# A change to a kernel

A Trainium2 kernel in Tile for eight cores. Each change is traced through the code before it is run; then its result is given, and at the end why.

## The inputs

From the reference program:

~~~python
kernel_name = 'mk_adaln_ffn_d1_seqx_r8_67c5cd'
~~~

The reference program's inputs, by name, type and shape, before any split over the cores:

~~~text
x: bfloat16 [64, 32, 512]
cond_512: bfloat16 [64, 64]
L0_cond_weights: bfloat16 [4, 32, 32, 3]
L0_cond_biases: bfloat16 [4, 32]
L0_cond_mod_w: bfloat16 [4, 32, 64]
L0_cond_mod_b: bfloat16 [4, 32]
L0_ffn_lora_A: bfloat16 [8, 16, 512]
L0_ffn_lora_B: bfloat16 [8, 512, 16]
L0_ffn_W: bfloat16 [512, 512]
L0_ffn_bias: bfloat16 [512]
L0_ffn_lora_weights: bfloat16 [8]
~~~

## The kernel

This version passes the check below.

~~~python
import numpy as np
import ml_dtypes
from concourse import mybir
from concourse.libnrt import (TRN2_NUM_CORES_PER_NODE, PhysicalAddress,
                              get_dma_mask_from_physical, logical_to_physical_core_id)
BF = mybir.dt.bfloat16
F32 = mybir.dt.float32
NODE = TRN2_NUM_CORES_PER_NODE
ALU = mybir.AluOpType
ACTF = mybir.ActivationFunctionType
EPS = 1e-8 * 288.0
BLUR = (0.125, 0.375, 0.375, 0.125)
def input_shard_spec():
    sh = ("core_a", "core_b", "hbm")
    return {"x": (sh, None, None), "cond_512": (sh, None)}
def bc(ap, axis, n):
    v = ap.unsqueeze(axis)
    shape = list(v.shape)
    shape[axis] = n
    return v.broadcast_to(shape)
def _consts():
    e32 = np.eye(32)
    ca = np.zeros((4, 32, 9, 32))
    for m in range(8):
        for k in range(3):
            if 0 <= m - k < 4:
                ca[k, :, m, :] = BLUR[m - k] * e32
    cu = np.zeros((4, 32, 5, 4, 32))
    for a in range(4):
        p, o = ((1, 0), (0, 1), (1, 1), (0, 2))[a]
        for i in range(3):
            for k in range(3):
                j = k - p - 1 + 2 * i
                if 0 <= j < 4:
                    cu[k, :, i + o, a, :] = 2 * BLUR[j] * e32
    sel = np.zeros((96, 3, 128))
    delta = np.zeros((96, 8))
    for s in range(8):
        for t in range(3):
            sel[t * 8 + s, 0, t] = 1
            sel[40 + t * 8 + s, 1, 125 + t] = 1
        sel[80 + s, 0, 3:] = 1
        sel[80 + s, 1, :125] = 1
        sel[80 + s, 2, :] = 1
    for r in range(88):
        delta[r, r % 8] = 1
    pat = np.zeros((128, 47))
    pat[:, 0:20] = 2.0
    pat[:, 0] = pat[:, 19] = 1.75
    pat[:, 22] = 2.0
    pat[:, 23:39] = 1.0
    pat[:, 41:47] = 1.0
    bfl = ml_dtypes.bfloat16
    early = ca.reshape(128, 288)[:96].astype(bfl)
    mid = np.concatenate([cu.reshape(128, 640), pat], 1)[:96].astype(bfl)
    late = np.concatenate([sel.reshape(96, 384), delta], 1).astype(bfl)
    return early, mid, late
def kernel(tc, ins, outs):
    nc = tc.nc
    x, style, out = ins["x"], ins["cond_512"], outs[0]
    cw, cbias = ins["L0_cond_weights"], ins["L0_cond_biases"]
    mw, mb = ins["L0_cond_mod_w"], ins["L0_cond_mod_b"]
    lA, lB = ins["L0_ffn_lora_A"], ins["L0_ffn_lora_B"]
    W, fbias, lw = ins["L0_ffn_W"], ins["L0_ffn_bias"], ins["L0_ffn_lora_weights"]
    np_early, np_mid, np_late = _consts()
    NE, NM, NL = np_early.shape[1], np_mid.shape[1], np_late.shape[1]
    d_early = nc.inline_tensor(np_early, name="k_early")
    d_mid = nc.inline_tensor(np_mid, name="k_mid")
    d_late = nc.inline_tensor(np_late, name="k_late")
    outr = out.rearrange("(b s) c l -> (s c) b l", s=4)
    V, SC, G, PE, SP = nc.vector, nc.scalar, nc.gpsimd, nc.tensor, nc.sync
    with tc.sbuf_pool(name="sb", bufs=1) as sb, tc.psum_pool(name="ps", bufs=1) as pp:
        ps = [pp.tile([128, 512], F32, name=f"ps{i}") for i in range(8)]
        def T(name, shape, dt=BF):
            return sb.tile(shape, dt, name=name)
        def flat(ap):
            return ap.rearrange("p a s -> p (a s)")
        wl = T("wl", [128, 32, 3])
        mwn = T("mwn", [128, 128])
        styn = T("styn", [128, 128])
        mwT = T("mwT", [65, 4, 4, 32])
        styT = T("styT", [65, 8])
        early = T("early", [96, NE])
        mid = T("mid", [96, NM])
        late = T("late", [96, NL])
        xed = T("xed", [32, 8, 14])
        xst = T("xst", [96, 8, 518])
        wn = T("wn", [128, 4, 512])
        an = T("an", [128, 512])
        bn = T("bn", [128, 8, 4, 16])
        lwc = T("lwc", [128, 1])
        bcol = T("bcol", [32, 4])
        xn = T("xn", [128, 2, 512])
        mine = T("mine", [128, 2, 512])
        identt = T("identt", [128, 128])
        onesq = T("onesq", [128, 128])
        ident = identt[:]
        i32 = identt[0:32, 0:32]
        ca = early[0:96, :]
        cu = mid[0:96, 0:640].rearrange("p (b m) -> p b m", b=5)
        pat1, pat2 = mid[0:32, 640:663], mid[0:32, 663:687]
        epsc = T("epsc", [128, 2], F32)
        r2 = T("r2", [128, 8, 32])
        r0 = T("r0", [128, 7, 32])
        r1 = T("r1", [128, 10, 32])
        xe = T("xe", [128, 16, 8])
        y0 = T("y0", [128, 16, 8])
        zt = T("zt", [128, 24, 8])
        wq = T("wq", [128, 2, 16, 8])
        lmask = T("lmask", [128, 2], F32)
        wt = T("wt", [96, 128])
        wtsq = T("wtsq", [96, 4, 4, 32])
        s32 = T("s32", [128, 4, 8], F32)
        s2 = T("s2", [128, 4, 8])
        sq = T("sq", [128, 4, 8], F32)
        d2 = T("d2", [128, 8], F32)
        g3 = T("g3", [128, 8], F32)
        g2 = T("g2", [128, 8], F32)
        g1 = T("g1", [128, 8], F32)
        sq10 = T("sq10", [128, 8], F32)
        E = T("E", [96, 2, 3, 4, 32])
        As = T("As", [128, 2, 4, 32])
        Ap = T("Ap", [128, 2, 2, 4, 32])
        Bp = T("Bp", [128, 2, 2, 4, 32])
        Dp = T("Dp", [128, 2, 2, 4, 32])
        fw = T("fw", [128, 480])
        fu = T("fu", [128, 288])
        bf32 = T("bf32", [32, 4], F32)
        bq = T("bq", [128, 4, 8])
        sb1 = T("sb1", [32, 8], F32)
        be1 = T("be1", [32, 23, 8], F32)
        bq2 = T("bq2", [128, 24, 8])
        b3p = T("b3p", [128, 12, 8])
        tmp2 = T("tmp2", [32, 23, 8], F32)
        S = T("S", [96, 8, 32])
        fb = T("fb", [128, 512])
        xnb = T("xnb", [128, 2, 512], F32)
        yc = T("yc", [128, 2, 4, 128], F32)
        lw2 = T("lw2", [128, 1], F32)
        FT = T("FT", [128, 4, 512])
        bo = T("bo", [128, 4, 128])
        bT = T("bT", [128, 512])
        q3c = T("q3c", [128, 2], F32)
        d3c = T("d3c", [128, 2], F32)
        yT = T("yT", [128, 2, 4, 128])
        wz = T("wz", [128, 128])
        pw, pq = ps[0], ps[1]
        ch = [ps[2], ps[3]]
        xr = x.rearrange("s c l -> c s l")
        Wr = W.rearrange("(b o) l -> o b l", o=128)
        def rr(t, b, n=4):
            return flat(t[:, b:b + n, :])
        def sc4(g, h, m):
            return bc(bc(g[:, 4 * h:4 * h + 4], 1, m), 3, 32)
        def msv(P, m):
            return P.rearrange("p (m s o) -> p m s o", m=m, s=4)
        def warm(n):
            for _ in range(n):
                PE.matmul(out=ps[7][:, 0:128], lhsT=wz[:], rhs=wz[:], start=True, stop=True)
        def ld_xst(h):
            for j in range(3):
                SP.dma_start(out=xst[32 * j:32 * j + 32, 4 * h:4 * h + 4, 4 - j:516 - j], in_=xr[:, 4 * h:4 * h + 4, :])
        def loads():
            V.memset(wz[:], 0.0)
            V.memset(styn[:], 0.0)
            V.memset(mwn[:, 64:128], 0.0)
            V.memset(onesq[:], 1.0)
            V.memset(epsc[:], EPS)
            V.memset(styT[:], 1.0)
            V.memset(xst[:, :, 0:4], 0.0)
            V.memset(xst[:, :, 514:518], 0.0)
            SP.dma_start(out=mwn[:, 0:64], in_=mw.rearrange("l c d -> (l c) d"))
            SP.dma_start(out=flat(wl[:]), in_=cw.rearrange("l o c k -> (l o) (c k)"))
            SP.dma_start(out=styn[0:8, 0:64], in_=style[:, :])
            SP.dma_start(out=mwT[64:65], in_=bc(mb[:, :].unsqueeze(0), 2, 4))
            SP.dma_start(out=early[:], in_=d_early[:, :])
            SP.dma_start(out=mid[:], in_=d_mid[:, :])
            SP.dma_start(out=bn[:].rearrange("p n q r -> p n (q r)"), in_=lB.rearrange("n (p q) r -> p n (q r)", q=4))
            SP.dma_start(out=wn[:, :, 0:256], in_=Wr[:, :, 0:256])
            SP.dma_start(out=lwc[:], in_=bc(lw[:], 1, 16), allow_slow_non_contiguous=True)
            SP.dma_start(out=an[:], in_=lA.rearrange("n r l -> (n r) l"))
            SP.dma_start(out=wn[:, :, 256:512], in_=Wr[:, :, 256:512])
            ld_xst(0)
            SP.dma_start(out=late[:], in_=d_late[:, :])
            ld_xst(1)
            SP.dma_start(out=fb[:], in_=fbias[:].partition_broadcast(128))
            for b in range(2):
                SP.dma_start(out=xn[:, b], in_=x[4 * b:4 * b + 4].rearrange("s c l -> (s c) l"))
        def early_consts():
            SC.activation(epsc[:, 1:2], epsc[:, 0:1], ACTF.Sqrt)
            G.affine_select(out=identt[:], in_=onesq[:], pattern=[[-1, 128]], compare_op=ALU.is_equal, fill=0.0,
                            base=0, channel_multiplier=1)
            V.memset(r2[:], 0.0)
            V.memset(r0[:], 0.0)
            V.memset(r1[:], 0.0)
            G.dma_start(out=bcol[:], in_=cbias.rearrange("l c -> c l"), allow_slow_non_contiguous=True)
            G.dma_start(out=xed[:, :, 0:7], in_=xr[:, :, 0:7], allow_slow_non_contiguous=True)
            G.dma_start(out=xed[:, :, 7:14], in_=xr[:, :, 505:512], allow_slow_non_contiguous=True)
            for t in (fw, fu, bq, bq2, b3p):
                V.memset(t[:], 0.0)
            V.memset(xe[:], 0.0)
            V.memset(y0[:], 0.0)
            V.memset(zt[:], 0.0)
            V.memset(wq[:], 0.0)
            V.memset(lmask[:, 0:1], 1.0)
            V.memset(lmask[0:3, 0:1], 0.0)
            V.memset(lmask[:, 1:2], 0.0)
            V.memset(lmask[0:125, 1:2], 1.0)
        def style_a():
            for i, P, eng in ((0, ps[1], V.tensor_copy), (1, ps[3], SC.copy)):
                PE.matmul(out=P[:, 0:64], lhsT=mwn[:], rhs=ident[:, 64 * i:64 * i + 64], start=True, stop=True)
                eng(mwT[0:64, 2 * i:2 * i + 2], bc(P[0:64, 0:64].rearrange("p (l c) -> p l c", l=2), 2, 4))
        def style_b():
            PE.matmul(out=ps[2][:, 0:8], lhsT=styn[:], rhs=ident[:, 0:8], start=True, stop=True)
            V.tensor_copy(styT[0:64, :], ps[2][0:64, 0:8])
        def wtrans():
            for k in range(3):
                PE.matmul(out=pw[32 * k:32 * k + 32, 0:128], lhsT=wl[:, :, k], rhs=ident, start=True, stop=True)
            V.tensor_copy(wt[:], pw[0:96, 0:128])
        def wsq():
            wv = bc(wt[:].rearrange("p (l c) -> p l c", l=4), 2, 4)
            V.tensor_tensor(wtsq[:], wv, wv, ALU.mult)
        def r2copy(lo, hi):
            for a in range(lo, hi):
                SC.copy(r2[32 * a:32 * a + 32, a:a + 3, :], wl[64:96].rearrange("p c k -> p k c"))
        def r0copy():
            for a in range(4):
                G.tensor_copy(r0[32 * a:32 * a + 32, a + 1:a + 4, :], wl[0:32].rearrange("p c k -> p k c"))
        def style_s():
            for l in range(4):
                PE.matmul(out=ps[6][:, 160 + 8 * l:168 + 8 * l], lhsT=mwT[:, l].rearrange("p r c -> p (r c)"), rhs=styT[:],
                          start=True, stop=True)
            SC.activation(flat(s2[:]), ps[6][:, 160:192], ACTF.Square)
            SC.copy(flat(s32[:]), ps[6][:, 160:192])
        def demod():
            for l in range(4):
                PE.matmul(out=pq[:, 192 + 8 * l:200 + 8 * l], lhsT=wtsq[:, l].rearrange("p r c -> p (r c)"),
                          rhs=s2[0:96, l, :], start=True, stop=True)
        def sqr():
            SC.activation(flat(sq[:]), pq[:, 192:224], ACTF.Sqrt, bias=epsc[:, 0:1])
        def g21():
            G.tensor_tensor(g2[:], s32[:, 2], s32[:, 1], ALU.mult)
        def sq10mul():
            G.tensor_tensor(sq10[:], sq[:, 1], sq[:, 0], ALU.mult)
        def amat():
            for m in range(2):
                PE.matmul(out=pw[:, 128 + 32 * m:160 + 32 * m], lhsT=ca[:, 128 * m:128 * m + 128],
                          rhs=wt[:, 96:128], start=True, stop=True)
        def r1mat():
            for b in range(5):
                PE.matmul(out=ps[5][:, 32 * b:32 * b + 32], lhsT=cu[:, b, :], rhs=wt[:, 32:64], start=True, stop=True)
        def r1c():
            SC.copy(r1[:, 2:7, :], ps[5][:, 0:160].rearrange("p (b o) -> p b o", b=5))
        def fwl():
            for k in range(3):
                PE.matmul(out=ps[4][0:32, 192 + 64 * k:256 + 64 * k], lhsT=wl[:, :, k],
                          rhs=ident.rearrange("p (l z) -> p l z", l=2)[:, :, 0:32], start=True, stop=True)
        def fwmat():
            for m in range(6):
                PE.matmul(out=ps[4][:, 32 * m:32 * m + 32], lhsT=ca[:, 32 * m:32 * m + 128], rhs=wt[:, 96:128],
                          start=True, stop=True)
        def fwc():
            SC.copy(fw[0:32, 0:384], ps[4][0:32, 0:384])
        def w02(l, k):
            c = 192 + 64 * k + 32 * (l == 2)
            return fw[:, c:c + 128]
        U = {(1, 0): 0, (1, 1): 32, (0, 0): 64, (1, 2): 96, (0, 1): 128, (0, 2): 160}
        def uf(p, i):
            return fu[:, U[p, i]:U[p, i] + 128]
        def fumat():
            c = 320
            for b in range(4):
                lo, hi = (32 if b == 3 else 0), (32 if b == 0 else 64)
                PE.matmul(out=ps[5][:, c:c + hi - lo], lhsT=rr(r1, b + 2), rhs=ident[:, lo:hi], start=True, stop=True)
                c += hi - lo
        def fuc():
            SC.copy(fu[0:32, 0:192], ps[5][0:32, 320:512])
        pa = pw[:, 128:192].rearrange("p (m o) -> p m o", m=2)
        def asmul(h):
            V.tensor_tensor(As[:], bc(pa, 2, 4), sc4(s32[:, 3], h, 2), ALU.mult)
        def apmul(h):
            if h == 0:
                V.tensor_tensor(Ap[:, 0], As[:], sc4(d2, 0, 2), ALU.mult)
            else:
                V.tensor_tensor(Ap[:, h], bc(pa, 2, 4), sc4(g3, h, 2), ALU.mult)
        def g3mul():
            V.tensor_tensor(g3[:], s32[:, 3], d2[:], ALU.mult)
        def d2r():
            V.reciprocal(d2[:], sq[:, 2])
        def g1r():
            V.reciprocal(g1[:], sq10[:])
        def d3r():
            V.reciprocal(d3c[:], q3c[:])
        def bmm(h):
            P, a0, a1 = ch[h], flat(Ap[:, h, 0]), flat(Ap[:, h, 1])
            PE.matmul(out=P[:, 0:128], lhsT=rr(r2, 0), rhs=a0, start=True, stop=True)
            PE.matmul(out=P[:, 128:256], lhsT=rr(r2, 4), rhs=a0, start=True, stop=False)
            PE.matmul(out=P[:, 128:256], lhsT=rr(r2, 0), rhs=a1, start=False, stop=True)
        def bmul(h):
            V.tensor_tensor(Bp[:, h], msv(ch[h][:, 0:256], 2), sc4(g2, h, 2), ALU.mult)
        def dmm(h):
            P, b0, b1 = ch[h], flat(Bp[:, h, 0]), flat(Bp[:, h, 1])
            PE.matmul(out=P[:, 0:128], lhsT=rr(r1, 2), rhs=b0, start=True, stop=False)
            PE.matmul(out=P[:, 0:128], lhsT=rr(r1, 0), rhs=b1, start=False, stop=True)
            PE.matmul(out=P[:, 128:256], lhsT=rr(r1, 6), rhs=b0, start=True, stop=False)
            PE.matmul(out=P[:, 128:256], lhsT=rr(r1, 4), rhs=b1, start=False, stop=True)
        def dmul(h):
            V.tensor_tensor(Dp[:, h], msv(ch[h][:, 0:256], 2), sc4(g1, h, 2), ALU.mult)
        def emm(h):
            P, d0, d1 = ch[h], flat(Dp[:, h, 0]), flat(Dp[:, h, 1])
            PE.matmul(out=P[0:96, 0:128], lhsT=rr(r0, 1, 3), rhs=d0, start=True, stop=True)
            PE.matmul(out=P[0:96, 128:256], lhsT=rr(r0, 4, 3), rhs=d0, start=True, stop=False)
            PE.matmul(out=P[0:96, 128:256], lhsT=rr(r0, 0, 3), rhs=d1, start=False, stop=True)
            PE.matmul(out=P[0:96, 256:384], lhsT=rr(r0, 3, 3), rhs=d1, start=True, stop=True)
        def emul(h):
            V.tensor_tensor(E[:, h], msv(ch[h][0:96, 0:384], 3), sc4(s32[0:96, 0], h, 3), ALU.mult)
        pe, psS = ps[5], ps[5]
        def xemul():
            V.tensor_tensor(xe[0:32, 1:15], xed[:].rearrange("p s q -> p q s"), bc(s32[0:32, 0], 1, 14), ALU.mult)
        def bias_a():
            G.tensor_copy(bf32[:], bcol[:])
        def bqm():
            G.tensor_tensor(bq[0:32], sq[0:32], bc(bf32[:], 2, 8), ALU.mult)
        def y015():
            G.tensor_tensor(y0[0:32, 15, :], bq[0:32, 0], g1[0:32], ALU.mult)
        def sb1m():
            G.tensor_tensor(sb1[:], s32[0:32, 2], bc(bf32[:, 1], 1, 8), ALU.mult)
        def be1m():
            G.tensor_tensor(be1[:], bc(sb1[:], 1, 23), bc(pat1, 2, 8), ALU.mult)
        def bq2m():
            G.tensor_tensor(bq2[0:32], bc(bq[0:32, 2], 1, 24), bc(pat2, 2, 8), ALU.mult)
        def b3pm():
            G.tensor_copy(b3p[0:32], bc(bq[0:32, 3], 1, 12))
        def d3col():
            for q in range(4):
                G.tensor_copy(q3c[32 * q:32 * q + 32], sq[32 * q:32 * q + 32, 3].rearrange("p (h s) -> p h s", h=2)[:, :, q])
        def edge0():
            o = pe[:, 0:96]
            PE.matmul(out=o, lhsT=ident, rhs=bc(bq[:, 0], 1, 12), start=True, stop=False)
            for k in range(3):
                PE.matmul(out=o.rearrange("p (w u s) -> p w u s", w=2, s=8), lhsT=w02(0, k),
                          rhs=xe[:].rearrange("p (w u) s -> p w u s", w=2)[:, :, k:k + 6, :], start=False, stop=(k == 2))
        def e0m():
            V.tensor_tensor(y0[0:32, 1:13], pe[0:32, 0:96].rearrange("p (u s) -> p u s", s=8), bc(g1[0:32], 1, 12), ALU.mult)
        pz = pe[:, 128:128 + 184].rearrange("p (z s) -> p z s", s=8)
        def edge1():
            pz5 = pe[:, 128:128 + 160].rearrange("p (w u q s) -> p w u q s", w=2, u=5, q=2)
            for p in range(2):
                for i in range(3):
                    rhs = y0[:, 0:14].rearrange("p (w u) s -> p w u s", w=2)[:, :, i:i + 5, :]
                    PE.matmul(out=pz5[:, :, :, p, :], lhsT=uf(p, i), rhs=rhs, start=(i == 0), stop=(i == 2))
            for i in range(3):
                PE.matmul(out=pz[:, 20:23], lhsT=uf(0, i), rhs=y0[:, 13:16], start=(i == 0), stop=(i == 2))
        def e1a():
            V.tensor_tensor(tmp2[:], pz[0:32], bc(g2[0:32], 1, 23), ALU.mult)
        def e1b():
            V.tensor_tensor(zt[0:32, 1:24], tmp2[:], be1[:], ALU.add)
        def edge2():
            o = pe[:, 320:512]
            PE.matmul(out=o, lhsT=ident, rhs=flat(bq2[:]), start=True, stop=False)
            for k in range(3):
                rhs = zt[:].rearrange("p (w u) s -> p w u s", w=2)[:, :, k:k + 8, :]
                PE.matmul(out=o[:, 0:128].rearrange("p (w u s) -> p w u s", w=2, s=8), lhsT=w02(2, k), rhs=rhs, start=False, stop=False)
            for k in range(3):
                PE.matmul(out=o[:, 144:192], lhsT=w02(2, k), rhs=bc(zt[:, 23], 1, 6), start=False, stop=(k == 2))
        def e2m():
            V.tensor_tensor(wq[0:32, :, 1:13].rearrange("p q h s -> p h q s"),
                            pe[0:32, 320:512].rearrange("p (h q s) -> p h q s", q=2, s=8),
                            bc(bc(g3[0:32], 1, 2), 1, 12), ALU.mult)
        def edge3():
            PE.matmul(out=psS[0:96, 0:32], lhsT=flat(b3p[:]), rhs=ident[:, 0:32], start=True, stop=False)
            for m in range(6):
                PE.matmul(out=psS[0:96, 0:32], lhsT=flat(wq[:, m % 2, m // 2:m // 2 + 12]), rhs=fw[:, 32 * m:32 * m + 32],
                          start=False, stop=(m == 5))
        def smul():
            V.tensor_tensor(S[:], bc(psS[0:96, 0:32], 1, 8), bc(late[:, 384:392], 2, 32), ALU.mult)
        def lora_a():
            G.tensor_scalar(lw2[:], lwc[:], 2.0, None, ALU.mult)
        def bom():
            V.tensor_copy(bo[:].rearrange("p q (n r) -> p q n r", n=8), bn[:].rearrange("p n q r -> p q n r"))
        def lora():
            for q in range(4):
                PE.matmul(out=ps[1][:].rearrange("p (o q) -> p o q", q=4)[:, :, q], lhsT=bo[:, q], rhs=ident, start=True, stop=True)
        def bTm():
            SC.activation(bT[:], ps[1][:], ACTF.Copy, scale=lw2[:, 0:1])
        FB = (6, 4, 0, 6)
        def ftr(lb):
            pf = ps[FB[lb]]
            for ob in range(4):
                PE.matmul(out=pf[:, 128 * ob:128 * ob + 128], lhsT=wn[:, ob, 128 * lb:128 * lb + 128], rhs=ident,
                          start=(ob == 0), stop=False, skip_group_check=True)
        def flora(lb):
            PE.matmul(out=ps[FB[lb]][:], lhsT=an[:, 128 * lb:128 * lb + 128], rhs=bT[:], start=False, stop=True, skip_group_check=True)
        def fevac(lb, eng=None):
            (eng or SC.copy)(FT[:, lb], ps[FB[lb]][:])
        CB = ((7, 2), (3, 7))
        LB = ((1, 2), (0, 3))
        def conv(h, j):
            P = ps[CB[h][j]]
            for i in range(2):
                lb = LB[j][i]
                for s in range(4):
                    o = P[:, 128 * i + 32 * s:128 * i + 32 * s + 32]
                    for g in range(3):
                        PE.matmul(out=o, lhsT=xst[:, 4 * h + s, 128 * lb + 3 * g:128 * lb + 3 * g + 128],
                                  rhs=E[:, h, g, s, :], start=(i == 0 and s == 0 and g == 0), stop=(g == 2),
                                  skip_group_check=True)
        def sedA():
            for i in range(2):
                PE.matmul(out=ps[1][:, 256 * i:256 * i + 256], lhsT=late[:, 128 * i:128 * i + 128], rhs=flat(S[:]),
                          start=True, stop=True)
        def sedB():
            PE.matmul(out=ps[5][:, 0:256], lhsT=late[:, 256:384], rhs=flat(S[:]), start=True, stop=True)
        def two(t, h, j):
            return t[:, h, 1:3] if j == 0 else t[:, h, 0:4:3]
        def ycopy(h, j):
            P = ps[CB[h][j]]
            src = P[:, 0:256].rearrange("p (b q) -> p b q", b=2)
            if j == 0:
                SC.copy(two(yc, h, 0), src)
            elif h == 0:
                V.tensor_tensor(two(yc, h, 1), src, bc(lmask[:], 2, 128), ALU.mult)
            else:
                for i in range(2):
                    SC.activation(yc[:, h, 3 * i], P[:, 128 * i:128 * i + 128], ACTF.Copy, scale=lmask[:, i:i + 1])
        def yevac(h, j):
            if j == 0:
                add = bc(ps[5][:, 128 * h:128 * h + 128], 1, 2)
            else:
                add = ps[1][:].rearrange("p (i q) -> p i q", i=2)[:, :, 128 * h:128 * h + 128]
            V.tensor_tensor(two(yT, h, j), two(yc, h, j), add, ALU.add)
        PB = ((4, 0), (6, 5))
        def ffn(h, c):
            for lb in (1, 2, 0, 3):
                PE.matmul(out=ps[PB[h][c]][:, 0:256], lhsT=yT[:, h, lb], rhs=FT[:, lb, 256 * c:256 * c + 256],
                          start=(lb == 1), stop=(lb == 3))
        def xnadd(h):
            G.tensor_tensor(xnb[:, h], xn[:, h], fb[:], ALU.add)
        def final(h, c):
            z = slice(256 * c, 256 * c + 256)
            V.scalar_tensor_tensor(mine[:, h, z], ps[PB[h][c]][:, 0:256], d3c[:, h:h + 1], xnb[:, h, z], ALU.mult, ALU.add)
        ET = mybir.EngineType
        with tc.manual_schedule(engines={ET.PE, ET.DVE, ET.Activation, ET.Pool, ET.SP}):
            loads()
            early_consts()
            warm(16)
            style_a()
            warm(2)
            wtrans()
            fwl()
            style_b()
            wsq()
            warm(4)
            style_s()
            r2copy(0, 2)
            bias_a()
            warm(4)
            amat()
            demod()
            sqr()
            asmul(0)
            warm(7)
            g21()
            r0copy()
            r2copy(2, 4)
            d2r()
            fwmat()
            apmul(0)
            r1mat()
            bqm()
            sq10mul()
            g3mul()
            r1c()
            bom()
            bq2m()
            bmm(0)
            apmul(1)
            fwc()
            lora()
            sb1m()
            bmul(0)
            fumat()
            d3col()
            bmm(1)
            xemul()
            fuc()
            ftr(0)
            g1r()
            dmm(0)
            lora_a()
            bmul(1)
            y015()
            edge0()
            bTm()
            be1m()
            d3r()
            ftr(1)
            e0m()
            dmm(1)
            dmul(0)
            b3pm()
            edge1()
            flora(1)
            e1a()
            flora(0)
            fevac(1)
            emm(0)
            e1b()
            ftr(2)
            emul(0)
            flora(2)
            fevac(0)
            edge2()
            dmul(1)
            fevac(2)
            conv(0, 0)
            e2m()
            edge3()
            conv(0, 1)
            ycopy(0, 0)
            smul()
            xnadd(0)
            emm(1)
            ycopy(0, 1)
            ftr(3)
            emul(1)
            flora(3)
            sedB()
            sedA()
            fevac(3)
            xnadd(1)
            yevac(0, 0)
            conv(1, 1)
            yevac(0, 1)
            ffn(0, 0)
            ycopy(1, 1)
            conv(1, 0)
            final(0, 0)
            yevac(1, 1)
            ffn(0, 1)
            ycopy(1, 0)
            yevac(1, 0)
            final(0, 1)
            ffn(1, 0)
            ffn(1, 1)
            final(1, 0)
            final(1, 1)
        recvS = [T(f"recvS{k}", [128, 3, 256]) for k in range(4)]
        recvX = [T(f"recvX{k}", [128, 4, 256]) for k in range(4)]
        allr = [r[:] for r in recvS + recvX]
        with tc.collective(replica_groups=[list(range(8))], shared_outs=allr, sems=8) as cc:
            for arm in tc.SwitchCoreId([mybir.EngineType.Pool], n=NODE):
                log = arm.logical
                rank = log % 8
                flag = arm.node_id_4 & 1
                root = PhysicalAddress.from_phys(logical_to_physical_core_id(log - rank, flag, trn_type="TRN2"))
                mask = get_dma_mask_from_physical(arm.pa.phys, root.phys)
                kw = dict(pid=root.pnc, routing_id=root.rid, dma_engine_mask=mask)
                if rank:
                    for k in range(4):
                        b, c = k // 2, k % 2
                        dst = recvS[k][:, rank - 1] if rank < 4 else recvX[k][:, rank - 4]
                        cc.remote_dma(dst, mine[:, b, 256 * c:256 * c + 256], remote_sem=cc.sems[k if rank < 4 else 4 + k], **kw)
                else:
                    cc.wait_entry_barrier(synchronizes=allr)
                    def total(lo, hi):
                        return sum(bin(get_dma_mask_from_physical(
                            logical_to_physical_core_id(log + r, flag, trn_type="TRN2"), root.phys)).count("1")
                            for r in range(lo, hi))
                    for k in range(4):
                        cc.wait_inc(cc.sems[k], total(1, 4), acquire=[recvS[k][:]])
                        cc.wait_inc(cc.sems[4 + k], total(4, 8), acquire=[recvX[k][:]])
        pid = SP.partition_id()
        with tc.If(pid == 0):
            def st_own(b, c):
                SP.dma_start(out=outr[:, b, 256 * c:256 * c + 256], in_=mine[:, b, 256 * c:256 * c + 256])
            def st_s(k):
                SP.dma_start(out=outr[:, k // 2 + 2:k // 2 + 8:2, 256 * (k % 2):256 * (k % 2) + 256], in_=recvS[k][:])
            def st_x(k):
                SP.dma_start(out=outr[:, k // 2 + 8:16:2, 256 * (k % 2):256 * (k % 2) + 256], in_=recvX[k][:])
            st_own(0, 0)
            st_s(0)
            st_own(0, 1)
            st_x(0)
            st_s(1)
            st_own(1, 0)
            st_x(1)
            st_s(2)
            st_own(1, 1)
            st_x(2)
            st_s(3)
            st_x(3)
~~~

## The check

Each version is built for the chip and then run in the instruction-level simulator with its race detector on. The run must end, and the outputs must be finite and agree with the reference within bounds. A version can fail by a data race, a semaphore race, a deadlock, NaN or inf, wrong values, a read of memory that it has not written, or a refusal by the build. The simulator fills memory that was never written with NaN and refuses most reads of bytes that still belong to an earlier tile. Tile gives a tile its slot at its first write; tiles of one tag take their slots in the order in which the code first writes them, while other ready work may be reordered; a deadlock over slots is found when the kernel is built.

## Change 1, to the kernel above

~~~diff
--- before.py
+++ after.py
@@ -12,7 +12,8 @@
 BLUR = (0.125, 0.375, 0.375, 0.125)
 def input_shard_spec():
     sh = ("core_a", "core_b", "hbm")
-    return {"x": (sh, None, None), "cond_512": (sh, None)}
+    return {"x": (sh, None, None), "cond_512": (sh, None),
+            "L0_ffn_W": (sh, None), "L0_ffn_lora_B": (None, sh, None)}
 def bc(ap, axis, n):
     v = ap.unsqueeze(axis)
     shape = list(v.shape)
@@ -83,9 +84,9 @@
         early = T("early", [96, NE])
         mid = T("mid", [96, NM])
         late = T("late", [96, NL])
-        xed = T("xed", [32, 8, 14])
+        xed = T("xed", [32, 8, 2, 7])
         xst = T("xst", [96, 8, 518])
-        wn = T("wn", [128, 4, 512])
+        wn = T("wn", [128, 512])
         an = T("an", [128, 512])
         bn = T("bn", [128, 8, 4, 16])
         lwc = T("lwc", [128, 1])
@@ -125,21 +126,19 @@
         Dp = T("Dp", [128, 2, 2, 4, 32])
         fw = T("fw", [128, 480])
         fu = T("fu", [128, 288])
-        bf32 = T("bf32", [32, 4], F32)
         bq = T("bq", [128, 4, 8])
         sb1 = T("sb1", [32, 8], F32)
-        be1 = T("be1", [32, 23, 8], F32)
         bq2 = T("bq2", [128, 24, 8])
         b3p = T("b3p", [128, 12, 8])
-        tmp2 = T("tmp2", [32, 23, 8], F32)
         S = T("S", [96, 8, 32])
         fb = T("fb", [128, 512])
         xnb = T("xnb", [128, 2, 512], F32)
         yc = T("yc", [128, 2, 4, 128], F32)
         lw2 = T("lw2", [128, 1], F32)
-        FT = T("FT", [128, 4, 512])
+        FT = T("FT", [128, 8, 4, 64])
+        ftl = T("ftl", [128, 4, 64])
         bo = T("bo", [128, 4, 128])
-        bT = T("bT", [128, 512])
+        bT = T("bT", [128, 64])
         q3c = T("q3c", [128, 2], F32)
         d3c = T("d3c", [128, 2], F32)
         yT = T("yT", [128, 2, 4, 128])
@@ -147,7 +146,6 @@
         pw, pq = ps[0], ps[1]
         ch = [ps[2], ps[3]]
         xr = x.rearrange("s c l -> c s l")
-        Wr = W.rearrange("(b o) l -> o b l", o=128)
         def rr(t, b, n=4):
             return flat(t[:, b:b + n, :])
         def sc4(g, h, m):
@@ -166,6 +164,8 @@
             V.memset(mwn[:, 64:128], 0.0)
             V.memset(onesq[:], 1.0)
             V.memset(epsc[:], EPS)
+            V.memset(wn[64:128], 0.0)
+            V.memset(bn[:], 0.0)
             V.memset(styT[:], 1.0)
             V.memset(xst[:, :, 0:4], 0.0)
             V.memset(xst[:, :, 514:518], 0.0)
@@ -175,17 +175,15 @@
             SP.dma_start(out=mwT[64:65], in_=bc(mb[:, :].unsqueeze(0), 2, 4))
             SP.dma_start(out=early[:], in_=d_early[:, :])
             SP.dma_start(out=mid[:], in_=d_mid[:, :])
-            SP.dma_start(out=bn[:].rearrange("p n q r -> p n (q r)"), in_=lB.rearrange("n (p q) r -> p n (q r)", q=4))
-            SP.dma_start(out=wn[:, :, 0:256], in_=Wr[:, :, 0:256])
-            SP.dma_start(out=lwc[:], in_=bc(lw[:], 1, 16), allow_slow_non_contiguous=True)
+            SP.dma_start(out=wn[0:64], in_=W[:, :])
+            SP.dma_start(out=bn[0:16].rearrange("p n q r -> p n (q r)"), in_=lB.rearrange("n (p q) r -> p n (q r)", q=4))
             SP.dma_start(out=an[:], in_=lA.rearrange("n r l -> (n r) l"))
-            SP.dma_start(out=wn[:, :, 256:512], in_=Wr[:, :, 256:512])
+            SP.dma_start(out=fb[:], in_=fbias[:].partition_broadcast(128))
+            SP.dma_start(out=xn[:, 0], in_=x[0:4].rearrange("s c l -> (s c) l"))
             ld_xst(0)
             SP.dma_start(out=late[:], in_=d_late[:, :])
+            SP.dma_start(out=xn[:, 1], in_=x[4:8].rearrange("s c l -> (s c) l"))
             ld_xst(1)
-            SP.dma_start(out=fb[:], in_=fbias[:].partition_broadcast(128))
-            for b in range(2):
-                SP.dma_start(out=xn[:, b], in_=x[4 * b:4 * b + 4].rearrange("s c l -> (s c) l"))
         def early_consts():
             SC.activation(epsc[:, 1:2], epsc[:, 0:1], ACTF.Sqrt)
             G.affine_select(out=identt[:], in_=onesq[:], pattern=[[-1, 128]], compare_op=ALU.is_equal, fill=0.0,
@@ -193,9 +191,10 @@
             V.memset(r2[:], 0.0)
             V.memset(r0[:], 0.0)
             V.memset(r1[:], 0.0)
+            G.dma_start(out=xed[:, :, 0], in_=xr[:, :, 0:7], allow_slow_non_contiguous=True)
+            G.dma_start(out=xed[:, :, 1], in_=xr[:, :, 505:512], allow_slow_non_contiguous=True)
             G.dma_start(out=bcol[:], in_=cbias.rearrange("l c -> c l"), allow_slow_non_contiguous=True)
-            G.dma_start(out=xed[:, :, 0:7], in_=xr[:, :, 0:7], allow_slow_non_contiguous=True)
-            G.dma_start(out=xed[:, :, 7:14], in_=xr[:, :, 505:512], allow_slow_non_contiguous=True)
+            G.dma_start(out=lwc[:], in_=bc(lw[:], 1, 16), allow_slow_non_contiguous=True)
             for t in (fw, fu, bq, bq2, b3p):
                 V.memset(t[:], 0.0)
             V.memset(xe[:], 0.0)
@@ -252,15 +251,16 @@
         def r1c():
             SC.copy(r1[:, 2:7, :], ps[5][:, 0:160].rearrange("p (b o) -> p b o", b=5))
         def fwl():
-            for k in range(3):
-                PE.matmul(out=ps[4][0:32, 192 + 64 * k:256 + 64 * k], lhsT=wl[:, :, k],
-                          rhs=ident.rearrange("p (l z) -> p l z", l=2)[:, :, 0:32], start=True, stop=True)
+            for j in range(2):
+                for k in range(3):
+                    PE.matmul(out=ps[4][32 * j:32 * j + 32, 192 + 64 * k:256 + 64 * k], lhsT=wl[:, :, k],
+                              rhs=ident.rearrange("p (l z) -> p l z", l=2)[:, :, 0:32], start=True, stop=True)
         def fwmat():
             for m in range(6):
                 PE.matmul(out=ps[4][:, 32 * m:32 * m + 32], lhsT=ca[:, 32 * m:32 * m + 128], rhs=wt[:, 96:128],
                           start=True, stop=True)
         def fwc():
-            SC.copy(fw[0:32, 0:384], ps[4][0:32, 0:384])
+            SC.copy(fw[0:64, 0:384], ps[4][0:64, 0:384])
         def w02(l, k):
             c = 192 + 64 * k + 32 * (l == 2)
             return fw[:, c:c + 128]
@@ -316,17 +316,15 @@
             V.tensor_tensor(E[:, h], msv(ch[h][0:96, 0:384], 3), sc4(s32[0:96, 0], h, 3), ALU.mult)
         pe, psS = ps[5], ps[5]
         def xemul():
-            V.tensor_tensor(xe[0:32, 1:15], xed[:].rearrange("p s q -> p q s"), bc(s32[0:32, 0], 1, 14), ALU.mult)
-        def bias_a():
-            G.tensor_copy(bf32[:], bcol[:])
+            V.tensor_tensor(xe[0:32, 1:15], xed[:].rearrange("p s w q -> p (w q) s"), bc(s32[0:32, 0], 1, 14), ALU.mult)
         def bqm():
-            G.tensor_tensor(bq[0:32], sq[0:32], bc(bf32[:], 2, 8), ALU.mult)
+            G.tensor_tensor(bq[0:32], sq[0:32], bc(bcol[:], 2, 8), ALU.mult)
         def y015():
             G.tensor_tensor(y0[0:32, 15, :], bq[0:32, 0], g1[0:32], ALU.mult)
         def sb1m():
-            G.tensor_tensor(sb1[:], s32[0:32, 2], bc(bf32[:, 1], 1, 8), ALU.mult)
+            G.tensor_tensor(sb1[:], s32[0:32, 2], bc(bcol[:, 1], 1, 8), ALU.mult)
         def be1m():
-            G.tensor_tensor(be1[:], bc(sb1[:], 1, 23), bc(pat1, 2, 8), ALU.mult)
+            G.tensor_tensor(zt[32:64, 1:24], bc(sb1[:], 1, 23), bc(pat1, 2, 8), ALU.mult)
         def bq2m():
             G.tensor_tensor(bq2[0:32], bc(bq[0:32, 2], 1, 24), bc(pat2, 2, 8), ALU.mult)
         def b3pm():
@@ -352,11 +350,9 @@
             for i in range(3):
                 PE.matmul(out=pz[:, 20:23], lhsT=uf(0, i), rhs=y0[:, 13:16], start=(i == 0), stop=(i == 2))
         def e1a():
-            V.tensor_tensor(tmp2[:], pz[0:32], bc(g2[0:32], 1, 23), ALU.mult)
-        def e1b():
-            V.tensor_tensor(zt[0:32, 1:24], tmp2[:], be1[:], ALU.add)
+            V.tensor_tensor(zt[0:32, 1:24], pz[0:32], bc(g2[0:32], 1, 23), ALU.mult)
         def edge2():
-            o = pe[:, 320:512]
+            o = ps[1][:, 320:512]
             PE.matmul(out=o, lhsT=ident, rhs=flat(bq2[:]), start=True, stop=False)
             for k in range(3):
                 rhs = zt[:].rearrange("p (w u) s -> p w u s", w=2)[:, :, k:k + 8, :]
@@ -365,7 +361,7 @@
                 PE.matmul(out=o[:, 144:192], lhsT=w02(2, k), rhs=bc(zt[:, 23], 1, 6), start=False, stop=(k == 2))
         def e2m():
             V.tensor_tensor(wq[0:32, :, 1:13].rearrange("p q h s -> p h q s"),
-                            pe[0:32, 320:512].rearrange("p (h q s) -> p h q s", q=2, s=8),
+                            ps[1][0:32, 320:512].rearrange("p (h q s) -> p h q s", q=2, s=8),
                             bc(bc(g3[0:32], 1, 2), 1, 12), ALU.mult)
         def edge3():
             PE.matmul(out=psS[0:96, 0:32], lhsT=flat(b3p[:]), rhs=ident[:, 0:32], start=True, stop=False)
@@ -380,19 +376,24 @@
             V.tensor_copy(bo[:].rearrange("p q (n r) -> p q n r", n=8), bn[:].rearrange("p n q r -> p q n r"))
         def lora():
             for q in range(4):
-                PE.matmul(out=ps[1][:].rearrange("p (o q) -> p o q", q=4)[:, :, q], lhsT=bo[:, q], rhs=ident, start=True, stop=True)
+                PE.matmul(out=ps[1][:, 0:64].rearrange("p (o q) -> p o q", q=4)[:, :, q], lhsT=bo[:, q],
+                          rhs=ident[:, 0:16], start=True, stop=True)
         def bTm():
-            SC.activation(bT[:], ps[1][:], ACTF.Copy, scale=lw2[:, 0:1])
-        FB = (6, 4, 0, 6)
-        def ftr(lb):
-            pf = ps[FB[lb]]
-            for ob in range(4):
-                PE.matmul(out=pf[:, 128 * ob:128 * ob + 128], lhsT=wn[:, ob, 128 * lb:128 * lb + 128], rhs=ident,
-                          start=(ob == 0), stop=False, skip_group_check=True)
-        def flora(lb):
-            PE.matmul(out=ps[FB[lb]][:], lhsT=an[:, 128 * lb:128 * lb + 128], rhs=bT[:], start=False, stop=True, skip_group_check=True)
-        def fevac(lb, eng=None):
-            (eng or SC.copy)(FT[:, lb], ps[FB[lb]][:])
+            SC.activation(bT[:], ps[1][:, 0:64], ACTF.Copy, scale=lw2[:, 0:1])
+        def ftr():
+            for lb in range(4):
+                PE.matmul(out=ps[6][:, 64 * lb:64 * lb + 64], lhsT=wn[:, 128 * lb:128 * lb + 128], rhs=ident[:, 0:64],
+                          start=(lb == 0), stop=False, skip_group_check=True)
+        def flora():
+            for lb in range(4):
+                PE.matmul(out=ps[6][:, 64 * lb:64 * lb + 64], lhsT=an[:, 128 * lb:128 * lb + 128], rhs=bT[:],
+                          start=False, stop=(lb == 3), skip_group_check=True)
+        def fevac():
+            SC.copy(ftl[:].rearrange("p b o -> p (b o)"), ps[6][:, 0:256])
+        def fsend():
+            inc = cc.remote_dma_broadcast_einops(FT[:].rearrange("p r b o -> p r (b o)"), ftl[:].rearrange("p b o -> p (b o)"),
+                                           remote_sem=cc.sems[8], repeat="R p f -> S p R f")
+            cc.wait_inc(cc.sems[8], inc, acquire=[FT[:]])
         CB = ((7, 2), (3, 7))
         LB = ((1, 2), (0, 3))
         def conv(h, j):
@@ -429,126 +430,119 @@
             else:
                 add = ps[1][:].rearrange("p (i q) -> p i q", i=2)[:, :, 128 * h:128 * h + 128]
             V.tensor_tensor(two(yT, h, j), two(yc, h, j), add, ALU.add)
-        PB = ((4, 0), (6, 5))
+        PB = ((4, 6), (0, 5))
         def ffn(h, c):
             for lb in (1, 2, 0, 3):
-                PE.matmul(out=ps[PB[h][c]][:, 0:256], lhsT=yT[:, h, lb], rhs=FT[:, lb, 256 * c:256 * c + 256],
+                PE.matmul(out=ps[PB[h][c]][:, 0:256], lhsT=yT[:, h, lb], rhs=FT[:, 4 * c:4 * c + 4, lb, :],
                           start=(lb == 1), stop=(lb == 3))
-        def xnadd(h):
-            G.tensor_tensor(xnb[:, h], xn[:, h], fb[:], ALU.add)
+        def xnadd(h, c):
+            z = slice(256 * c, 256 * c + 256)
+            G.tensor_tensor(xnb[:, h, z], xn[:, h, z], fb[:, z], ALU.add)
         def final(h, c):
             z = slice(256 * c, 256 * c + 256)
             V.scalar_tensor_tensor(mine[:, h, z], ps[PB[h][c]][:, 0:256], d3c[:, h:h + 1], xnb[:, h, z], ALU.mult, ALU.add)
-        ET = mybir.EngineType
-        with tc.manual_schedule(engines={ET.PE, ET.DVE, ET.Activation, ET.Pool, ET.SP}):
-            loads()
-            early_consts()
-            warm(16)
-            style_a()
-            warm(2)
-            wtrans()
-            fwl()
-            style_b()
-            wsq()
-            warm(4)
-            style_s()
-            r2copy(0, 2)
-            bias_a()
-            warm(4)
-            amat()
-            demod()
-            sqr()
-            asmul(0)
-            warm(7)
-            g21()
-            r0copy()
-            r2copy(2, 4)
-            d2r()
-            fwmat()
-            apmul(0)
-            r1mat()
-            bqm()
-            sq10mul()
-            g3mul()
-            r1c()
-            bom()
-            bq2m()
-            bmm(0)
-            apmul(1)
-            fwc()
-            lora()
-            sb1m()
-            bmul(0)
-            fumat()
-            d3col()
-            bmm(1)
-            xemul()
-            fuc()
-            ftr(0)
-            g1r()
-            dmm(0)
-            lora_a()
-            bmul(1)
-            y015()
-            edge0()
-            bTm()
-            be1m()
-            d3r()
-            ftr(1)
-            e0m()
-            dmm(1)
-            dmul(0)
-            b3pm()
-            edge1()
-            flora(1)
-            e1a()
-            flora(0)
-            fevac(1)
-            emm(0)
-            e1b()
-            ftr(2)
-            emul(0)
-            flora(2)
-            fevac(0)
-            edge2()
-            dmul(1)
-            fevac(2)
-            conv(0, 0)
-            e2m()
-            edge3()
-            conv(0, 1)
-            ycopy(0, 0)
-            smul()
-            xnadd(0)
-            emm(1)
-            ycopy(0, 1)
-            ftr(3)
-            emul(1)
-            flora(3)
-            sedB()
-            sedA()
-            fevac(3)
-            xnadd(1)
-            yevac(0, 0)
-            conv(1, 1)
-            yevac(0, 1)
-            ffn(0, 0)
-            ycopy(1, 1)
-            conv(1, 0)
-            final(0, 0)
-            yevac(1, 1)
-            ffn(0, 1)
-            ycopy(1, 0)
-            yevac(1, 0)
-            final(0, 1)
-            ffn(1, 0)
-            ffn(1, 1)
-            final(1, 0)
-            final(1, 1)
         recvS = [T(f"recvS{k}", [128, 3, 256]) for k in range(4)]
         recvX = [T(f"recvX{k}", [128, 4, 256]) for k in range(4)]
         allr = [r[:] for r in recvS + recvX]
-        with tc.collective(replica_groups=[list(range(8))], shared_outs=allr, sems=8) as cc:
+        with tc.collective(replica_groups=[list(range(8))], shared_outs=allr + [FT[:]], sems=9) as cc:
+            ET = mybir.EngineType
+            with tc.manual_schedule(engines={ET.PE, ET.DVE, ET.Activation, ET.Pool, ET.SP}):
+                loads()
+                early_consts()
+                warm(16)
+                style_a()
+                warm(2)
+                wtrans()
+                fwl()
+                style_b()
+                wsq()
+                warm(4)
+                style_s()
+                r2copy(0, 2)
+                warm(4)
+                amat()
+                demod()
+                sqr()
+                asmul(0)
+                warm(7)
+                g21()
+                r0copy()
+                r2copy(2, 4)
+                d2r()
+                xemul()
+                r1mat()
+                apmul(0)
+                fwmat()
+                sq10mul()
+                ftr()
+                r1c()
+                sb1m()
+                g3mul()
+                bom()
+                bqm()
+                bmm(0)
+                fwc()
+                lora_a()
+                apmul(1)
+                fumat()
+                b3pm()
+                lora()
+                g1r()
+                d3col()
+                fuc()
+                bmul(0)
+                bmm(1)
+                bTm()
+                edge0()
+                y015()
+                bmul(1)
+                dmm(0)
+                bq2m()
+                flora()
+                d3r()
+                e0m()
+                dmm(1)
+                be1m()
+                dmul(0)
+                fevac()
+                edge1()
+                dmul(1)
+                emm(0)
+                fsend()
+                xnadd(0, 0)
+                e1a()
+                emm(1)
+                emul(0)
+                edge2()
+                xnadd(0, 1)
+                conv(0, 0)
+                e2m()
+                emul(1)
+                edge3()
+                conv(0, 1)
+                ycopy(0, 0)
+                xnadd(1, 1)
+                smul()
+                sedB()
+                xnadd(1, 0)
+                sedA()
+                ycopy(0, 1)
+                yevac(0, 0)
+                conv(1, 1)
+                yevac(0, 1)
+                ffn(0, 0)
+                ycopy(1, 1)
+                conv(1, 0)
+                final(0, 0)
+                yevac(1, 1)
+                ffn(0, 1)
+                ycopy(1, 0)
+                yevac(1, 0)
+                final(0, 1)
+                ffn(1, 0)
+                ffn(1, 1)
+                final(1, 0)
+                final(1, 1)
             for arm in tc.SwitchCoreId([mybir.EngineType.Pool], n=NODE):
                 log = arm.logical
                 rank = log % 8
~~~

### Trace

1. Hunks in order.
- `input_shard_spec`: `L0_ffn_W` is split on axis 0 and `L0_ffn_lora_B` on axis 1, eight ways.
- Tiles: `xed` [32,8,2,7]; `wn` [128,512]; `FT` [128,8,4,64]; new `ftl` [128,4,64]; `bT` [128,64]; `bf32`, `be1`, `tmp2` and `Wr` go.
- `loads`: memsets of `wn[64:128]` and `bn`; loads of the shards; `fb`, `xn` earlier; `lwc` moves to the Pool queue.
- `fwl`/`fwc`: a second copy in partitions 32:64 of ps[4].
- Edge path: `bcol` is read directly; `be1m` writes `zt[32:64]`; `e1a` writes `zt[0:32]`; `e1b` goes; `edge2` moves to ps[1][:,320:512].
- FFN weight path: `lora`, `bTm`, `ftr`, `flora`, `fevac` cover 64 columns in ps[1] and ps[6]; new `fsend` on `cc.sems[8]`.
- `PB` becomes ((4,6),(0,5)); `ffn` reads `FT[:, 4c:4c+4, lb, :]`; `xnadd` is split by halves.
- The schedule is reordered and moved inside `tc.collective`, with `FT` shared and nine semaphores.

2. Shard shapes. `wn[128,4,512]` formerly held 512 rows, so a shard has 64 rows and `wn[0:64]` takes it. `lB` was "n (p q) r" with p=128, q=4; a shard has 64, so p=16 and `bn[0:16]` fits. Partitions 64:128 of `wn` and 16:128 of `bn` come from the memsets; the `bn` memset precedes its DMA in program order and Tile tracks that overlap. No uninitialised operand reaches PE.

3. Does the local transposed weight have the right columns? In `lora`, q=0 writes columns 0,4,...,60, and q=3 writes 3,7,...,63. Column 4p+q comes from `bo[p,q]`, matching the (p q) split. `bTm` reads 0:64, all written. `ftr`: lb=0 starts at column 0, lb=3 writes 192:256. Only lb=0 has `start=True`; the Trainium skill's PSUM page says it clears the bits over the whole bank in the quadrants written, so lb=1..3 overwrite and `flora` accumulates. Between `ftr()` and `flora()` no other call writes ps[6]; `style_s` was read before. The group is intact.

4. Gather indexing. `ftl` is (b o), 256 elements; `FT` viewed "p r (b o)" has 8 × 256. The pattern `R p f -> S p R f` places source rank R in slot R on each receiver S. Global column 64r+o for half c uses r=4c..4c+3: c=0 gives columns 0:256, c=1 gives 256:512. `ffn` writes 256 PSUM columns from a [128,4,64] operand. `edge0` likewise pairs a flat 96-column output with a [128,12,8] operand, so the shapes count equal. Values match, given shards in rank order, which `x` and the output placement by `rank` also rest on.

5. Can the exchange race? No compute instruction writes `FT` locally; its only readers are the `ffn` calls, after `cc.wait_inc(cc.sems[8], inc, acquire=[FT[:]])`. Index 8 is within nine, and the final gather uses 0..7, so increments do not mix. `ftl` is written once by `fevac`, before `fsend`. `FT` is in `shared_outs`, so it is declared to the collective's entry handling. The root's later `wait_entry_barrier(synchronizes=allr)` omits `FT`, but that list concerns the receive buffers; how the builder combines the two uses is not printed. The acquire orders the `FT` reads.

6. Can the wait hang? If it stands on Pool, what follows there is `xnadd` and the final exchange. What precedes it, `be1m`, `bq2m`, `d3col`, `y015`, needs only local data. `fevac` on ScalarE needs `flora`, which needs `bTm` and `ftr`; none needs `FT`. Each core sends before it waits, so no cycle among the eight.

7. Does doubling `fw` rows corrupt other uses? `fwl` j=1 writes ps[4][32:64,192:384]; `fwmat` writes all 128 partitions of 0:192. So `fwc`'s [0:64,0:384] is wholly written. `edge0` multiplies rows 32:64 by `xe`, zero there; `edge3` by `wq`, also zero there from memset. `edge2` alone has nonzero `zt[32:64]`: it sums w·(g2·pz) + w·be1, the product formerly taken on the sum. For k=2, `w02(2,2)` is columns 352:480, inside 480, the tail zeroed. `zt` column 0 stays zero; 1:24 is 23 columns, matching `pat1`; column 23 repeated six times includes both halves. The rounding differs slightly, within bf16.

8. `be1m` legality: Pool inputs start at partition 0, output at 32. `r0copy` likewise moves `wl[0:32]` to 32·a on Pool, in SBUF only. The mixed F32 and bf16 operands resemble the old form. `bcol` feeds `bqm` and `sb1m` after its DMA, and both `sb1m` and `bqm` precede their consumers `be1m`, `y015`, `edge0`, `bq2m`, `b3pm`.

9. PSUM reuse. ps[1]: `demod` at 192:224 is read by `sqr`; `lora` 0:64 is read by `bTm`; `edge2` starts later, and `e2m` reads 320:512 before `edge3`, `smul`, `sedA`. ps[5]: `r1c` and `fuc` precede `edge0`; `edge1` uses 128:312; `smul` reads 0:32 before `sedB`; `yevac(1,0)` reads before `ffn(1,1)`. ps[2]: `emul(0)` precedes `conv(0,1)`. ps[3]: `emul(1)` precedes `conv(1,0)`. ps[7]: `ycopy(0,0)` precedes `conv(1,1)`. ps[6]: `fevac` precedes `ffn(0,1)`. ps[0]: `apmul(1)` precedes `ffn(1,0)`. Cross-engine ordering on a bank comes from Tile.

10. Remaining order: `d2r`, then `apmul(0)`; `g3mul`, then `apmul(1)`; `sq10mul`, `g1r`, then `y015`, `e0m`, `dmul`; `lora_a` before `bTm`; `xemul` before `edge0`; `d3col` before `d3r`; all four `xnadd` halves before their `final`. The `xed` merge (w q) has strides 7 and 1, so it collapses, 14 columns as before.

11. Forecast: no local fault was found. The riskiest new access is the remote write into `FT`, closed by `acquire=[FT[:]]` and its own semaphore 8; what remains is the unprinted behaviour of the broadcast call inside a manual schedule. A pass is expected.

Verdict before the run: it passes the check (chance of passing: 76 in 100).

### Result

The version passed the check.

## Why change 1 passed

A near version read memory that it had not written, or went out of bounds:

~~~text
concourse.bass_interp.WorkerFailure: Worker process crashed during simulation: 1 (exit code 1), 2 (exit code 1), 3 (exit code 1), 4 (exit code 1), 5 (exit code 1), 6 (exit code 1), 7 (exit code 1), 8 (exit code 1)
Worker 1 raised RuntimeError: Attempt to read data for sbuf tensor FT_162 (id: 60) accessed memory that's uninitialized
(The other workers' errors are in this exception's `raised`, and on stderr.)
~~~

From that version to this one:

~~~diff
--- before.py
+++ after.py
@@ -392,7 +392,7 @@
             SC.copy(ftl[:].rearrange("p b o -> p (b o)"), ps[6][:, 0:256])
         def fsend():
-            cc.remote_dma_broadcast_einops(FT[:].rearrange("p r b o -> p r (b o)"), ftl[:].rearrange("p b o -> p (b o)"),
+            inc = cc.remote_dma_broadcast_einops(FT[:].rearrange("p r b o -> p r (b o)"), ftl[:].rearrange("p b o -> p (b o)"),
                                            remote_sem=cc.sems[8], repeat="R p f -> S p R f")
-            cc.wait_inc(cc.sems[8], 16, acquire=[FT[:]])
+            cc.wait_inc(cc.sems[8], inc, acquire=[FT[:]])
         CB = ((7, 2), (3, 7))
         LB = ((1, 2), (0, 3))
@@ -475,4 +475,5 @@
                 fwmat()
                 sq10mul()
+                ftr()
                 r1c()
                 sb1m()
@@ -498,4 +499,5 @@
                 dmm(0)
                 bq2m()
+                flora()
                 d3r()
                 e0m()
@@ -503,7 +505,9 @@
                 be1m()
                 dmul(0)
+                fevac()
                 edge1()
                 dmul(1)
                 emm(0)
+                fsend()
                 xnadd(0, 0)
                 e1a()
~~~

The place most easily broken is `FT`. No local compute instruction writes it: `fevac` fills only `ftl`, and the `ffn` calls read `FT`. The rule of the collective calls is that `cc.wait_inc` by default executes nothing by itself; it makes this core's later reads of the `acquire=` buffers wait for the declared count. Two things must therefore hold: the broadcast is issued, and its full count is declared before the first `ffn`.

The passing version has both. `ftr()`, `flora()`, `fevac()` and `fsend()` stand in the schedule in that order, `fsend()` ahead of `ffn(0, 0)`, and `inc` comes from the broadcast call itself.

The near version defines those helpers, but the hunks add all four calls, so there they were not called. Nothing filled `FT`, and no wait was declared on it, so `ffn` read it unwritten. The message names `FT_162` as "uninitialized".

The near version's `fsend` also held a literal 16. A `repeat=` push adds 2 per sender, 16 over eight senders, or 32 for a Shared destination. That line was not run, since `fsend` was never called there, and it played no part in the failure.

On a chip. No chip run of this version is shown, and a pass in the simulator leaves that open.

The trace in hindsight. Step 5 decided it: `FT` has no local compute writer, its readers come after the wait, and the acquire orders its reads. Step 5 never computed `inc`, and did not quote the schedule's `fsend()` call that puts the wait ahead of `ffn(0, 0)`.

Step 6, "If it stands on Pool", followed by "Each core sends before it waits": the wait executes nothing by default and holds no engine; the later `FT` reads wait. Its result, no cycle, stands.

Step 9, "`apmul(1)` precedes `ffn(1,0)`", is true.

Step 5 left open how the entry barrier covers `FT`, and step 11 left open the broadcast inside a manual schedule; the pass settles both for the simulator only. Step 4 rested on a guess at the `R`/`S` pattern, which the pass supports.

To carry over. When a buffer's only writer becomes a broadcast from other cores, check that the sending helper is called in the schedule before the first reader, and that the count declared with `acquire=` is the full one the call returns.
